# A change to a kernel

A Trainium2 kernel in raw Bass. Each change is traced through the code before it is run; then its result is given, and at the end why.

## The inputs

From the reference program:

~~~python
kernel_name = 'mk_prb_d1_jaxref_r2_6b548a'
_drawn_inputs = setup_inputs
def setup_inputs(seed: int=0):
    np.random.seed(seed)
    _w = jnp.asarray
    def _L0_attn_setup():
        import jax, jax.numpy as jnp
        import numpy as np
        N, B, C = (144, 64, 512)
        H = 16
        P_PER_TASK = 4
        NUM_TASKS = 7
        def _prompt_mask(n, p, num_tasks, dtype):
            P = (num_tasks + 1) * p
            r = jnp.arange(n)[:, None]
            c = jnp.arange(n)[None, :]
            blocked = (c < P) & ~((r < P) & (r >= c // p * p))
            return jnp.where(blocked, -jnp.inf, 0.0).astype(dtype)
        key = jax.random.key(seed)
        k1, k2, k3 = jax.random.split(key, 3)
        x = jax.random.normal(k1, (N, B, C), dtype=jnp.float32)
        Wqkv = jax.random.normal(k2, (3 * C, C), dtype=jnp.float32) * 0.02
        bqkv = jnp.zeros((3 * C,), dtype=jnp.float32)
        Wproj = jax.random.normal(k3, (C, C), dtype=jnp.float32) * 0.02
        bproj = jnp.zeros((C,), dtype=jnp.float32)
        return {'x': x, 'Wqkv': Wqkv, 'bqkv': bqkv, 'Wproj': Wproj, 'bproj': bproj}
    _L0_attn_in = _L0_attn_setup()
    def _L0_ffn_setup():
        import jax, jax.numpy as jnp
        import numpy as np
        FP8_MAX = 448.0
        SCALE = 1.0
        _FP8_DTYPE = getattr(jnp, 'float8_e4m3fn', jnp.float16)
        def quantize_e4m3(t, scale):
            return jnp.clip(t / scale, -FP8_MAX, FP8_MAX).astype(_FP8_DTYPE)
        key = jax.random.key(seed)
        kx, kw = jax.random.split(key)
        B, N, C, F = (8, 2048, 512, 512)
        x = jax.random.normal(kx, (B, N, C), dtype=jnp.float32)
        weight = jax.random.normal(kw, (F, C), dtype=jnp.float32) * 0.02
        bias = jnp.zeros((F,), dtype=jnp.float32)
        return {'x': x, 'weight': weight, 'bias': bias}
    _L0_ffn_in = _L0_ffn_setup()
    _d = {'L0_attn_x': _L0_attn_in['x'], 'L0_attn_Wqkv': _L0_attn_in['Wqkv'], 'L0_attn_bqkv': _L0_attn_in['bqkv'], 'L0_attn_Wproj': _L0_attn_in['Wproj'], 'L0_attn_bproj': _L0_attn_in['bproj'], 'L0_ffn_weight': _L0_ffn_in['weight'], 'L0_ffn_bias': _L0_ffn_in['bias']}
    _x0 = _d['L0_attn_x']
    _d['L0_attn_x'] = jax.random.normal(jax.random.fold_in(jax.random.key(seed), 1), (8, 2048, 512), dtype=_x0.dtype)
    del _x0
    return _d
def setup_inputs(seed=0):
    import zlib
    import numpy as np
    out = dict(_drawn_inputs(seed))
    spreads = {'L0_attn_bqkv': (0.0, 0.1), 'L0_attn_bproj': (0.0, 0.1), 'L0_ffn_bias': (0.0, 0.1)}
    factors = {}
    for name, (base, spread) in spreads.items():
        noise = np.random.default_rng([zlib.crc32(name.encode()), seed]).standard_normal(out[name].shape)
        drawn = base * np.exp(spread * noise) if base else spread * noise
        out[name] = jnp.asarray(drawn.astype(out[name].dtype))
    for name, factor in factors.items():
        out[name] = (out[name] * factor).astype(out[name].dtype)
    return out
~~~

## The kernel

This version passes the check below. Parts that the changes do not touch are left out, as marked.

~~~python
from contextlib import ExitStack
import concourse.bass as bass
from concourse import mybir
F32 = mybir.dt.float32
F16 = mybir.dt.float16
BF16 = mybir.dt.bfloat16
FP8 = mybir.dt.float8e4
I32 = mybir.dt.int32
ALU = mybir.AluOpType
ACT = mybir.ActivationFunctionType
AX_X = mybir.AxisListType.X
AX_XY = mybir.AxisListType.XY
P = 128
N = 8
B = 2048
C = 512
H = 16
D = C // H
KC = C // P
QKV = 3 * C
EPS = 1e-5
PROMPT = 4
TILES = N * B // P
PAIR = 2 * N
QUAD = 4 * C
# ... lines 26 to 28 left out
L_STATS, L_CENTRE, L_NORM, L_KV, L_Q, L_FIRST, L_QK, L_SHIFT, L_SOFT, L_PV, L_SUM, L_RES, L_SPLIT, L_LIN, L_PROJ = \
    1, 2, 3, 4, 5, 7, 8, 9, 10, 11, 12, 12, 13, 14, 15
XT, OT, PRODS = 4, 2, 4
def units_before(n):
    g, r = n // N, n % N
    return UNITS * g + r + max(0, r - 4)
def keys_of(n):
    return PROMPT if n % N < PROMPT else N
def key_units(n):
    return [(units_before(n) + q, 4 * q) for q in range(1 if n % N < PROMPT else 2)]
def heavy_count(i, n):
    return i * N + (n // N) * 4 + max(0, n % N - 3)
def last_unit(n):
    return units_before(n + 1) - 1
def tile_count(i, n):
    return i * PAIR + (n + 1)
def ring_count(i, n, size):
    return i * (PAIR // size) + n // size + 1
def unit_count(i, u):
    return i * (2 * UNITS) + (u + 1)
def after(eng, sem, count):
# ... lines 50 to 64 stand in the diff
    return not isinstance(i, int) or 0 <= i * PAIR + j - lag < TILES
def at(i, j, first_slot):
    return isinstance(i, int) and (i, j) == (0, first_slot)
def run_slots(eng, slot):
    for j in range(PAIR):
        slot(0, j)
    for i in range(1, TILES // PAIR):
        for j in range(PAIR):
# ... lines 73 to 75 left out
def attention_and_fp8_linear(nc, x, Wqkv, bqkv, Wproj, bproj, Wffn, bffn, out):
    x_v = x.rearrange("n (i two b) c -> n i two b c", two=2, b=P)
    out_v = out.rearrange("n (i two b) c -> n i two b c", two=2, b=P)
    with ExitStack() as ctx:
# ... lines 80 to 83 left out
        def sem(name):
            return ctx.enter_context(nc.semaphore(name))
# ... lines 86 to 117 left out
        xT = sb("xT", [P, XT, 2 * KC, P], F16)
        xT8 = sb("xT8", [P, PAIR, KC // 2, P], F16)
        kv = sb("kv", [P, 2 * 2 * N * C], F32)
        k_all = kv[:, 0:2 * N * C].rearrange("p (g m c) -> p g m c", g=2, m=N)
        v_all = kv[:, 2 * N * C:4 * N * C].rearrange("p (g c m) -> p g c m", g=2, m=N)
# ... lines 123 to 131 left out
        probs = sb("probs", [P, 2, H, N], F32)
        prod_pv = sb("prod_pv", [P, PRODS, QUAD], F32)
        o_nat = sb("o_nat", [P, 2, C], F32)
        o16 = sb("o16", [P, 2, 2 * C], F16)
        oT = sb("oT", [P, OT, 2 * KC, P], F16)
# ... lines 137 to 194 left out
        xT_moved = [sem(f"xT_moved{k}") for k in range(XT)]
        xT8_moved = [sem(f"xT8_moved{k}") for k in range(2)]
        oT_moved = [sem(f"oT_moved{k}") for k in range(OT)]
# ... lines 198 to 209 left out
        k_kept, v_kept, lin_rounded = (sem(n) for n in ("k_kept", "v_kept", "lin_rounded"))
# ... lines 211 to 215 left out
        shifted_ready = sem("shifted_ready")
        exps_ready = sem("exps_ready")
        sum_ready = sem("sum_ready")
# ... lines 219 to 224 stand in the diff
        proj_summed = sem("proj_summed")
        proj_scaled = sem("proj_scaled")
        y_ready = sem("y_ready")
        o_turned_sum, late_hi_ready, o_rest_ready, late_lo_ready, minus_ident_ready = (
            sem(n) for n in ("o_turned_sum", "late_hi_ready", "o_rest_ready", "late_lo_ready", "minus_ident_ready"))
        late_shifted, late_p_ready, late_pv_multiplied, late_o_lo_ready, late_y_ready = (
            sem(n) for n in ("late_shifted", "late_p_ready", "late_pv_multiplied", "late_o_lo_ready", "late_y_ready"))
        def late_bank(t):
            return {0: proj_ps, 1: q_ps[0], 2: q_ps[1], 3: q_ps[2]}[(late_turn(t) - 1) % 4] if t >= FIRST_LATE else proj_ps
# ... lines 234 to 240 stand in the diff
            if t >= TILES - 2:
                at = (0, 2 * N * C)[TILES - 1 - t] + q * QUAD
# ... lines 243 to 249 stand in the diff
        KEYS, VALUES, QUERIES, PROJ = range(4)
        w_loaded = (wk_loaded, wv_loaded, wq_loaded, wproj_loaded)
        PART_BANKS = (lin_ps, proj_ps, v_ps, q_ps[0], q_ps[1], q_ps[2], lin_ps, proj_ps,
# ... lines 253 to 255 left out
        TOP_BANKS = (q_ps[3], q_ps[3], lin_ps)
# ... lines 257 to 271 left out
        def _(sp):
# ... lines 273 to 285 left out
            def slot(i, j):
# ... lines 287 to 304 left out
                if live(i, j, L_NORM):
# ... lines 306 to 316 left out
                    sp.dma_start_transpose(xT[:, n % XT, :, :], x16[:, n % 2, :]).then_inc(xT_moved[n % XT], 16)
# ... lines 318 to 335 left out
            def ending():
                sp.wait_ge(x_lo_ready, TILES)
                for t in range(LATE_XS, TILES):
                    sp.dma_start(xn[:, t % 4, :], x_v[t % N, t // PAIR, (t // N) % 2]).then_inc(x_loaded[t % 4], 16)
                def load_residual(t):
                    sp.wait_ge(y_stored[t % 4], 16 * (ring_count(0, t, 4) - 1))
                    sp.dma_start(xs[:, t % 4, :], x_v[t % N, t // PAIR, (t // N) % 2]).then_inc(res_loaded[t % 4], 16)
                def store(t):
                    if t >= FIRST_LATE:
                        sp.wait_ge(late_y_ready, late_turn(t))
# ... lines 346 to 365 stand in the diff
            for k in range(4):
                sp.wait_ge(y_stored[k], 16 * (TILES // 4))
        @block.gpsimd
        def _(pool):
# ... lines 370 to 377 left out
            def split_into_rows(b, rows):
# ... lines 379 to 381 left out
                nc.gpsimd.tensor_tensor(bias_rest, b, hi, ALU.subtract).then_inc(bias_steps, 1)
# ... lines 383 to 385 left out
                nc.gpsimd.tensor_tensor(bias_rest, bias_rest, mid, ALU.subtract).then_inc(bias_steps, 1)
# ... lines 387 to 396 left out
            def scale_out_biases():
                pool.wait_ge(scales_ready, 3)
                pool.wait_ge(out_biases_loaded, 32)
                nc.gpsimd.tensor_tensor(bo_all, bo_all, bffn_all, ALU.add).then_inc(bias_steps, 1)
                pool.wait_ge(bias_steps, 1)
                nc.gpsimd.tensor_scalar(bo_all, bo_all, out_unscale[:, 0:1], 1.0, ALU.mult,
# ... lines 403 to 409 stand in the diff
            def shift(i, n):
                keys = keys_of(n)
                after(pool, max_ready, tile_count(i, n))
                after(pool, exps_ready, tile_count(i, n - 2))
                nc.gpsimd.tensor_tensor(shifted[:, n % 2, :, 0:keys], scores[:, n % 2, :, 0:keys],
                                        row_max[:, n % 2, :].unsqueeze(2).broadcast_to([P, H, keys]),
                                        ALU.subtract).then_inc(shifted_ready, 1)
            def low_half_of_o(i, n):
                after(pool, o_hi_ready, tile_count(i, n))
                nc.gpsimd.tensor_tensor(o16[:, n % 2, C:2 * C], o_nat[:, n % 2, :], o16[:, n % 2, 0:C],
                                        ALU.subtract).then_inc(o_lo_ready, 1)
            def first_key(i, n):
                after(pool, q_copied, heavy_count(i, n))
                after(pool, k_kept, tile_count(i, N * (n // N)))
                after(pool, qk_reduced, unit_count(i, units_before(n - 1)))
                nc.gpsimd.tensor_tensor(prod_qk[:, 0, :], q_first[:, :], k_all[:, (n // N) % 2, 0, :],
                                        ALU.mult).then_inc(first_key_multiplied, 1)
            def add_residual(i, n):
                after(pool, proj_scaled, tile_count(i, n))
                after(pool, res_loaded[n % 4], 16 * ring_count(i, n, 4))
                nc.gpsimd.tensor_tensor(xs[:, n % 4, :], xs[:, n % 4, :], projected[:, :],
                                        ALU.add).then_inc(y_ready, 1)
            def products(i, n, u, m0):
# ... lines 433 to 438 stand in the diff
                nc.gpsimd.tensor_tensor(o, v, p, ALU.mult).then_inc(pv_multiplied, 1)
            def slot(i, j):
                if at(i, j, L_KV):
                    scale_bias(k_bias, bk_loaded, KEYS, k_bias_ready)
                if at(i, j, L_KV + 1):
                    scale_bias(q_bias, bq_loaded, QUERIES, q_bias_ready)
                if at(i, j, 7):
                    scale_out_biases()
                if at(i, j, 9):
# ... lines 448 to 465 left out
                if live(i, j, L_NORM):
                    n = j - L_NORM
                    after(pool, x_hi_q_ready, tile_count(i, n))
                    nc.gpsimd.tensor_tensor(x16[:, n % 2, C:2 * C], xn[:, n % 4, :], x16[:, n % 2, 0:C],
                                            ALU.subtract).then_inc(x_lo_ready, 1)
# ... lines 471 to 478 left out
            def late_products(t, q):
                u = units_before(t) + q
                v = v_all[:, (t // N) % 2, :, 4 * q:4 * q + 4].rearrange("p (h d) m -> p h d m", d=D)
                p = probs[:, t % 2, :, 4 * q:4 * q + 4].unsqueeze(2).broadcast_to([P, H, D, 4])
                o = late_products_place(t, q).rearrange("p (h d m) -> p h d m", d=D, m=4)
                pool.wait_ge(probs_ready, t + 1)
                pool.wait_ge(v_kept, TILES)
                if t >= TILES - 2:
                    pool.wait_ge(qk_multiplied, units_before(TILES - N))
                    pool.wait_ge(first_key_multiplied, heavy_count(0, TILES - N - 1))
                    pool.wait_ge(pv_multiplied, units_before(TILES - N))
                elif u - PRODS < units_before(SUMMED[0]):
                    pool.wait_ge(pv_summed, u - PRODS + 1)
                else:
                    pool.wait_ge(o_turned_sum, u - PRODS - units_before(SUMMED[0]) + 1)
                nc.gpsimd.tensor_tensor(o, v, p, ALU.mult).then_inc(pv_multiplied, 1)
            def ending():
# ... lines 496 to 509 left out
                probabilities(0, t, N)
                late_products(t, 0)
                shift(0, t + 2)
                late_products(t, 1)
                t = TILES - 3
                probabilities(0, t, PROMPT)
                late_products(t, 0)
                t = TILES - 2
# ... lines 518 to 526 stand in the diff
        def _(act):
            def high_parts(first, last):
                for w in range(first, last):
                    hi, _, c, col, what = part_place(w)
                    act.wait_ge(scales_ready, SCALE_OF[what] + 1)
                    act.wait_ge(w_transposed, w + 1)
                    nc.scalar.activation(hi[:, c, col:col + 512], PART_BANKS[w][:, :], ACT.Copy,
# ... lines 534 to 539 stand in the diff
                    act.wait_ge(q_bias_ready, 1)
                    act.wait_ge(banks_opened, 2)
                nc.scalar.activation(q_ps[n % 4][:, :], q_bias[:, :], ACT.Copy).then_inc(q_preset, 1)
            def slot(i, j):
                if at(i, j, L_KV):
# ... lines 545 to 553 left out
                if live(i, j, L_SOFT):
# ... lines 555 to 558 left out
                    nc.scalar.activation(exps[:, n % 4, :, 0:keys], shifted[:, n % 2, :, 0:keys], ACT.Exp,
                                         scale=exp_scale[:, 0:1]).then_inc(exps_ready, 1)
                if live(i, j, L_FIRST) and keys_of(j - L_FIRST) == N:
# ... lines 562 to 564 left out
                    nc.scalar.activation(q_first[:, :], q_ps[n % 4][:, :], ACT.Copy).then_inc(q_copied, 1)
                if live(i, j, L_Q):
                    preset_q(i, j - L_Q)
                if live(i, j, L_CENTRE):
# ... lines 569 to 572 left out
                    nc.scalar.activation(var_eps[:, :], mean_var[:, r, 1:2], ACT.Copy, bias=EPS).then_inc(var_ready, 1)
                    after(act, centred_ready, tile_count(i, n - 1))
                    nc.scalar.activation(minus_mean[:, :], mean_var[:, r, 0:1], ACT.Copy,
                                         scale=-1.0).then_inc(minus_mean_ready, 1)
                if live(i, j, L_SPLIT):
# ... lines 578 to 581 left out
                    nc.scalar.activation(o16[:, n % 2, 0:C], o_nat[:, n % 2, :], ACT.Copy).then_inc(o_hi_ready, 1)
                if live(i, j, L_NORM):
# ... lines 584 to 586 left out
                    nc.scalar.activation(xn[:, n % 4, :], xn[:, n % 4, :], ACT.Copy,
                                         scale=rstd[:, n % 2, :]).then_inc(xn_ready, 1)
# ... lines 589 to 601 left out
                if live(i, j, L_PROJ):
# ... lines 603 to 605 left out
                    nc.scalar.activation(projected[:, :], proj_ps[:, :], ACT.Copy,
                                         scale=out_scale[:, 0:1]).then_inc(proj_scaled, 1)
                if live(i, j, L_LIN):
# ... lines 609 to 611 left out
                    nc.scalar.activation(linear16[:, :], lin_ps[:, :], ACT.Copy).then_inc(lin_rounded, 1)
                    if at(i, j, L_LIN):
                        act.wait_ge(v_bias_projected, 1)
                        act.wait_ge(out_bias_summed, 1)
                    after(act, lin_rounded, tile_count(i, n))
# ... lines 617 to 622 stand in the diff
                    after(act, k_summed, tile_count(i, n))
                    after(act, qk_multiplied, unit_count(i, UNITS * (g - 1) - 1))
                    nc.scalar.activation(k_all[:, g % 2, n % N, :], k_ps[:, :], ACT.Copy).then_inc(k_kept, 1)
# ... lines 626 to 631 stand in the diff
                    n = j - L_KV
                    g = n // N
                    after(act, v_summed, tile_count(i, n))
                    after(act, pv_multiplied, unit_count(i, UNITS * (g - 1) - 1))
                    nc.scalar.activation(v_all[:, g % 2, :, n % N], v_ps[:, :], ACT.Copy).then_inc(v_kept, 1)
            def exponentials(t, shifted_sem, count):
                keys = keys_of(t)
                act.wait_ge(shifted_sem, count)
                act.wait_ge(probs_ready, t - 4 + 1)
                nc.scalar.activation(exps[:, t % 4, :, 0:keys], shifted[:, t % 2, :, 0:keys], ACT.Exp,
                                     scale=exp_scale[:, 0:1]).then_inc(exps_ready, 1)
            def copy_query(t):
# ... lines 644 to 653 stand in the diff
                nc.scalar.activation(projected[:, :], proj_ps[:, :], ACT.Copy,
                                     scale=out_scale[:, 0:1]).then_inc(proj_scaled, 1)
            def round_linear(t):
                act.wait_ge(lin_summed, turn(t))
                act.wait_ge(proj_preset, turn(t) - 1)
                nc.scalar.activation(linear16[:, :], lin_ps[:, :], ACT.Copy).then_inc(lin_rounded, 1)
            def preset_late(t):
                act.wait_ge(lin_rounded, turn(t))
                if t <= FIRST_LATE:
                    act.wait_ge(proj_scaled, t)
                elif late_turn(t) <= 4:
                    act.wait_ge(qk_multiplied, units_before(TILES - 4 + late_turn(t) - 1))
                else:
                    act.wait_ge(late_y_ready, late_turn(t) - 4)
                nc.scalar.activation(late_bank(t)[:, :], linear16[:, :], ACT.Copy,
                                     scale=out_unscale[:, 0:1]).then_inc(proj_preset, 1)
            def high_of_turned(t):
                act.wait_ge(o_turned_sum, summed_turn(t))
                act.wait_ge(q_summed, TILES)
                if t - XT in SUMMED:
                    act.wait_ge(proj_summed, turn(t - XT))
                nc.scalar.activation(late_oT(t)[:, 0:KC, :].rearrange("p c b -> p (c b)"), sum_bank(t)[:, :],
                                     ACT.Copy).then_inc(late_hi_ready, 1)
            def low_of_turned(t):
                act.wait_ge(o_rest_ready, summed_turn(t))
                nc.scalar.activation(late_oT(t)[:, KC:2 * KC, :].rearrange("p c b -> p (c b)"), sum_bank(t)[:, :],
                                     ACT.Copy).then_inc(late_lo_ready, 1)
            def ending():
# ... lines 682 to 688 stand in the diff
                scale_projected(t - 10)
                preset_late(t - 9)
                high_of_turned(t - 7)
                exponentials(t - 4, shifted_ready, t - 3)
                round_linear(t - 8)
                scale_projected(t - 9)
                preset_late(t - 8)
                low_of_turned(t - 7)
                copy_query(t - 1)
                high_of_turned(t - 6)
                round_linear(t - 7)
                preset_late(t - 7)
                exponentials(t - 3, shifted_ready, t - 2)
                low_of_turned(t - 6)
# ... lines 703 to 728 stand in the diff
        def _(pe):
            def turn_parts(first, last):
                for w in range(first, last):
# ... lines 732 to 762 left out
            def split_products(acc, t, w_hi, w_lo, col, first=True):
                parts = [(c, w, c) for c in range(KC) for w in (w_hi, w_lo)] + [(KC + c, w_hi, c) for c in range(KC)]
                for k, (tc, w, c) in enumerate(parts):
                    last = nc.tensor.matmul(acc[:, :], t[:, tc, :], w[:, c, col:col + 512],
# ... lines 767 to 774 left out
            def slot(i, j):
# ... lines 776 to 790 left out
                if live(i, j, L_PROJ):
# ... lines 792 to 797 left out
                    split_products(proj_ps, oT[:, n % OT, :, :], wproj_hi, wproj_lo, 0, first=False).then_inc(proj_summed, 1)
                if live(i, j, L_LIN) and not live(i, j, L_PROJ):
                    wait_for_lin(i, j)
                if live(i, j, L_LIN):
                    n = j - L_LIN
                    x8_pairs = xT8[:, n % PAIR, :, :].bitcast(FP8).rearrange("p j (t e) -> p j t e", e=2)
                    for c in range(KC):
                        last = nc.tensor.matmul(lin_ps[:, :], x8_pairs[:, c // 2, :, c % 2], wffn_q[:, c, :],
                                                start=c == 0, stop=c == KC - 1)
                    last.then_inc(lin_summed, 1)
                if live(i, j, L_KV):
# ... lines 809 to 812 left out
                    split_products(k_ps, t, wqkv_hi, wqkv_lo, C, first=False).then_inc(k_summed, 1)
# ... lines 814 to 823 left out
                if live(i, j, L_Q):
                    n = j - L_Q
                    after(pe, q_preset, tile_count(i, n))
                    split_products(q_ps[n % 4], xT[:, n % XT, :, :], wqkv_hi, wqkv_lo, 0,
                                   first=False).then_inc(q_summed, 1)
                if at(i, j, L_Q):
                    turn_tops(2)
                    spread_scale(2)
            def late_linear(t):
                pe.wait_ge(xT8_moved[t % 2], 16 * ring_count(0, t, 2))
                pe.wait_ge(lin_rounded, turn(t) - 1)
                x8_pairs = xT8[:, t % PAIR, :, :].bitcast(FP8).rearrange("p j (t e) -> p j t e", e=2)
                for c in range(KC):
                    last = nc.tensor.matmul(lin_ps[:, :], x8_pairs[:, c // 2, :, c % 2], wffn_q[:, c, :],
# ... lines 838 to 847 stand in the diff
                        pe.wait_ge(k_kept, TILES)
                        pe.wait_ge(v_kept, TILES)
                units = len(key_units(t))
                of_key = late_products_place(t, q).rearrange("p (c m) -> p m c", m=4)
                for c in range(KC):
                    for m in range(4):
                        last = nc.tensor.matmul(sum_bank(t)[:, c * P:(c + 1) * P], of_key[:, m, c * P:(c + 1) * P],
                                                ident[:, :], start=q == 0 and c == 0 and m == 0, stop=False,
                                                is_transpose=True, skip_group_check=True)
                if q == units - 1:
                    last.then_inc(o_turned_sum, 1)
            def rest(t):
                pe.wait_ge(minus_ident_ready, 1)
                pe.wait_ge(late_hi_ready, summed_turn(t))
                nc.tensor.matmul(sum_bank(t)[:, :], minus_ident, late_oT(t)[:, 0:KC, :].rearrange("p c b -> p (c b)"),
                                 start=False, stop=True, skip_group_check=True).then_inc(o_rest_ready, 1)
            def late_projection(t):
                acc = proj_ps if t < IN_TURN[0] else late_bank(t)
                o = late_oT(t)
                pe.wait_ge(proj_preset, t + 1 if t < IN_TURN[0] else turn(t))
# ... lines 868 to 874 stand in the diff
                                         skip_group_check=True)
                if t in SUMMED:
                    pe.wait_ge(late_lo_ready, summed_turn(t))
                for c in range(KC):
                    last = nc.tensor.matmul(acc[:, :], o[:, KC + c, :], wproj_hi[:, c, 0:C], start=False,
                                            stop=c == KC - 1, skip_group_check=True)
                last.then_inc(proj_summed, 1)
            def ending():
# ... lines 883 to 891 left out
                late_projection(t - 8)
                rest(t - 6)
                late_projection(t - 7)
                late_linear(t - 6)
                sum_unit(t - 5, 0)
                late_projection(t - 6)
                late_linear(t - 5)
                rest(t - 5)
                late_projection(t - 5)
# ... lines 901 to 920 stand in the diff
        def _(dve):
            def largest_of_rows(what):
                part = amax_part[:, what:what + 1]
                dve.wait_ge(w_loaded[what], 16)
                step = nc.vector.tensor_reduce(part, whole(what), AX_X, ALU.max, apply_absolute_value=True)
                if what in (VALUES, PROJ):
                    step.then_inc(amax_parts, 1)
                    return
                step.then_inc(amax_steps, 1)
# ... lines 930 to 940 left out
            def scale_of(s):
# ... lines 942 to 951 left out
                nc.vector.tensor_scalar(scale_row[:, 0:1].bitcast(I32), exponent[:, :], -1.0, 259.0 * 2 ** 23,
                                        ALU.mult, ALU.add).then_inc(scale_steps, 1)
                nc.vector.tensor_scalar(scale_row[:, 1:2].bitcast(I32), exponent[:, :], 5.0 * 2 ** 23, None,
                                        ALU.subtract).then_inc(scale_steps, 1)
                dve.wait_ge(scale_steps, done + 5)
                nc.vector.tensor_copy(scale_row16[:, :], scale_row[:, :]).then_inc(scale_row_ready, 1)
            def keep_scale(s):
                dve.wait_ge(scale_spread, s + 1)
                step = nc.vector.tensor_copy(scales[:, s, :], TOP_BANKS[s][:, 2 * P:2 * P + 2])
# ... lines 961 to 1007 left out
            def slot(i, j):
# ... lines 1009 to 1038 left out
                if at(i, j, 7):
                    dve.wait_ge(q_half_ready, 1)
                    dve.wait_ge(small_ready, 2)
                    nc.vector.scalar_tensor_tensor(out=q_apart, in0=q_half_small, scalar=-2.0, in1=q_small,
                                                   op0=ALU.mult, op1=ALU.add).then_inc(wffn_halved, 1)
                    dve.wait_ge(wffn_halved, 2)
                    for e in range(2):
                        of_pair = lambda t: t.rearrange("p (q n e) -> p q e n", e=2, n=P)[:, :, e, :]
                        nc.vector.scalar_tensor_tensor(out=wffn_16.rearrange("p (q e n) -> p q e n", e=2, n=P)[:, :, e, :],
                                                       in0=of_pair(q_half), scalar=2.0, in1=of_pair(q_apart),
                                                       op0=ALU.mult, op1=ALU.add).then_inc(wffn_joined, 1)
# ... lines 1050 to 1055 left out
                    nc.vector.scalar_tensor_tensor(out=oT[:, 0, KC:2 * KC, :], in0=v_bias,
                                                   scalar=scale_at(VALUES), in1=oT[:, 0, 0:KC, :],
                                                   op0=ALU.mult, op1=ALU.subtract).then_inc(v_bias_split, 1)
                if at(i, j, 9):
                    dve.wait_ge(v_bias_projected, 1)
                    dve.wait_ge(out_biases_scaled, 1)
                    nc.vector.tensor_tensor(bo_all, proj_ps[:, :], bo_all, ALU.add).then_inc(out_bias_summed, 1)
                if live(i, j, L_STATS):
                    n = j - L_STATS
                    after(dve, x_loaded[n % 4], 16 * ring_count(i, n, 4))
# ... lines 1066 to 1068 left out
                    after(dve, stats_ready, tile_count(i, n))
                if live(i, j, L_SUM):
                    n = j - L_SUM
# ... lines 1072 to 1077 stand in the diff
                                            AX_XY, ALU.add).then_inc(pv_summed, units)
                if live(i, j, L_STATS):
                    n = j - L_STATS
                    nc.vector.bn_aggr(mean_var[:, n % 2, :], stats[:, :]).then_inc(mean_var_ready, 1)
                if live(i, j, L_QK):
                    n = j - L_QK
                    scores_of_unit(i, n, *key_units(n)[0])
                if live(i, j, L_SOFT):
                    softmax_sum(i, j - L_SOFT)
                if live(i, j, L_QK):
                    n = j - L_QK
                    keys = keys_of(n)
                    for u, m0 in key_units(n)[1:]:
                        scores_of_unit(i, n, u, m0)
                    largest_scores(i, n)
            def second_probabilities(t):
                dve.wait_ge(inv_ready, t + 1)
                dve.wait_ge(qk_multiplied, units_before(TILES))
                nc.vector.tensor_tensor(second_p(t), exps[:, t % 4, :, 4:N],
                                        inv_sum[:, t % 4, :].unsqueeze(2).broadcast_to([P, H, 4]),
                                        ALU.mult).then_inc(late_p_ready, 1)
            def second_products(t):
# ... lines 1100 to 1106 stand in the diff
                    dve.wait_ge(pv_multiplied, units_before(TILES - N))
                else:
                    dve.wait_ge(o_turned_sum, summed_turn(TILES - 5))
                nc.vector.tensor_tensor(o, v, p, ALU.mult).then_inc(late_pv_multiplied, 1)
            def late_sum(t):
                dve.wait_ge(proj_summed, turn(t))
                if t >= LATE_XS:
                    dve.wait_ge(x_loaded[t % 4], 16 * (TILES // 4 + 1))
                else:
# ... lines 1116 to 1121 stand in the diff
                    scores_of_unit(0, t, *key_units(t)[0])
                    softmax_sum(0, t - 2)
                    scores_of_unit(0, t, *key_units(t)[1])
# ... lines 1125 to 1128 left out
                nc.vector.tensor_tensor(shifted[:, t % 2, :, :], scores[:, t % 2, :, :],
                                        row_max[:, t % 2, :].unsqueeze(2).broadcast_to([P, H, N]),
                                        ALU.subtract).then_inc(late_shifted, 1)
                softmax_sum(0, t - 1)
                second_probabilities(t - 2)
# ... lines 1134 to 1155 stand in the diff
_INS = ['L0_attn_x', 'L0_attn_Wqkv', 'L0_attn_bqkv', 'L0_attn_Wproj', 'L0_attn_bproj', 'L0_ffn_weight', 'L0_ffn_bias']
def kernel(**inputs):
    import numpy as np
# ... lines 1159 to 1171 left out
~~~

## The check

Each version is built for the chip and then run in the instruction-level simulator with its race detector on. The run must end, and the outputs must be finite and agree with the reference within bounds. A version can fail by a data race, a semaphore race, a deadlock, NaN or inf, wrong values, a read of memory that it has not written, or a refusal by the build. The simulator fills memory that was never written with NaN and refuses most reads of bytes that still belong to an earlier tile.

## Change 1, to the kernel above

~~~diff
--- before.py
+++ after.py
@@ -50,15 +50,17 @@
     if not isinstance(count, int) or count > 0:
         eng.wait_ge(sem, count)
 ENDING = TILES + 5
-SUMMED = (TILES - 7, TILES - 6, TILES - 5, TILES - 3, TILES - 2, TILES - 1)
-SHARED = TILES - 3
-IN_TURN = (TILES - 9, TILES - 8, TILES - 7, TILES - 6, TILES - 5, TILES - 3, TILES - 2, TILES - 4, TILES - 1)
+SUMMED = (TILES - 7, TILES - 6, TILES - 5, TILES - 3, TILES - 1)
+SHARED = (TILES - 3, TILES - 2)
+IN_TURN = (TILES - 9, TILES - 8, TILES - 7, TILES - 6, TILES - 5, TILES - 3, TILES - 4, TILES - 1, TILES - 2)
 FIRST_LATE = TILES - 8
 LATE_XS = TILES - 4
 def turn(t):
     return IN_TURN[0] + 1 + IN_TURN.index(t)
 def late_turn(t):
     return IN_TURN.index(t)
+def tile(i, n):
+    return i * PAIR + n
 def summed_turn(t):
     return SUMMED.index(t) + 1
 def live(i, j, lag):
@@ -219,6 +221,7 @@
         inv_ready = sem("inv_ready")
         probs_ready = sem("probs_ready")
         pv_multiplied = sem("pv_multiplied")
+        last_key_multiplied = sem("last_key_multiplied")
         pv_summed = sem("pv_summed")
         o_hi_ready = sem("o_hi_ready")
         o_lo_ready = sem("o_lo_ready")
@@ -234,7 +237,9 @@
         def sum_bank(t):
             return (k_ps, v_ps)[(summed_turn(t) - 1) % 2]
         def late_oT(t):
-            return xT[:, t % XT, :, :] if t in SUMMED else oT[:, t % OT, :, :]
+            return xT[:, t % XT, :, :] if t in SUMMED or t == TILES - 2 else oT[:, t % OT, :, :]
+        def late_half(t):
+            return (1 if t == TILES - 2 else t) % 2
         def late_xs(t):
             return xn[:, t % 4, :] if t >= LATE_XS else xs[:, t % 4, :]
         def late_products_place(t, q):
@@ -243,7 +248,7 @@
                 return kv[:, at:at + QUAD]
             return prod_pv[:, (units_before(t) + q) % PRODS, :]
         def second_p(t):
-            at = 4 * H * (t - SHARED)
+            at = 4 * H * SHARED.index(t)
             return q_ps[3][:, at:at + 4 * H].rearrange("p (h m) -> p h m", m=4)
         minus_ident = x16[:, 0, 0:P]
         banks = (lin_ps, proj_ps, k_ps, v_ps, *q_ps)
@@ -346,20 +351,22 @@
                     else:
                         sp.wait_ge(y_ready, t + 1)
                     sp.dma_start(out_v[t % N, t // PAIR, (t // N) % 2], late_xs(t)).then_inc(y_stored[t % 4], 16)
-                def turn_o(t, count, sem_lo):
+                def turn_o(t, count, sem_lo, place_free):
                     sp.wait_ge(sem_lo, count)
-                    sp.wait_ge(proj_summed, t - OT + 1)
-                    sp.dma_start_transpose(oT[:, t % OT, :, :], o16[:, t % 2, :]).then_inc(oT_moved[t % OT], 16)
+                    sp.wait_ge(proj_summed, place_free)
+                    sp.dma_start_transpose(late_oT(t), o16[:, late_half(t), :]).then_inc(oT_moved[late_half(t)], 16)
                 load_residual(TILES - 7)
-                turn_o(TILES - 8, TILES - 7, o_lo_ready)
+                turn_o(TILES - 8, TILES - 7, o_lo_ready, TILES - 9)
                 store(TILES - 10)
                 load_residual(TILES - 6)
                 store(TILES - 9)
                 load_residual(TILES - 5)
                 store(TILES - 8)
                 store(TILES - 7)
-                turn_o(TILES - 4, 1, late_o_lo_ready)
-                for t in IN_TURN[3:]:
+                turn_o(TILES - 4, 1, late_o_lo_ready, turn(TILES - 6))
+                store(TILES - 6)
+                turn_o(TILES - 2, 2, late_o_lo_ready, turn(TILES - 6))
+                for t in IN_TURN[4:]:
                     store(t)
             run_slots(sp, slot)
             ending()
@@ -403,7 +410,11 @@
                                         ALU.mult).then_inc(out_biases_scaled, 1)
             def probabilities(i, n, keys):
                 after(pool, inv_ready, tile_count(i, n))
-                after(pool, pv_multiplied, unit_count(i, last_unit(n - 2)))
+                if tile(i, n) == TILES - 1:
+                    pool.wait_ge(pv_multiplied, units_before(n - 2) + 1)
+                else:
+                    after(pool, pv_multiplied, unit_count(i, last_unit(n - 2)))
+                after(pool, last_key_multiplied, min(heavy_count(i, n - 2), heavy_count(0, TILES - N - 1)))
                 nc.gpsimd.tensor_tensor(probs[:, n % 2, :, 0:keys], exps[:, n % 4, :, 0:keys],
                                         inv_sum[:, n % 4, :].unsqueeze(2).broadcast_to([P, H, keys]),
                                         ALU.mult).then_inc(probs_ready, 1)
@@ -433,6 +444,8 @@
                 v = v_all[:, (n // N) % 2, :, m0:m0 + 4].rearrange("p (h d) m -> p h d m", d=D)
                 p = probs[:, n % 2, :, m0:m0 + 4].unsqueeze(2).broadcast_to([P, H, D, 4])
                 o = prod_pv[:, u % PRODS, :].rearrange("p (h d m) -> p h d m", d=D, m=4)
+                if m0:
+                    v, p, o = v[:, :, :, 0:3], p[:, :, :, 0:3], o[:, :, :, 0:3]
                 after(pool, probs_ready, tile_count(i, n))
                 after(pool, v_kept, tile_count(i, N * (n // N) + m0 + 3))
                 after(pool, pv_summed, unit_count(i, u - PRODS))
@@ -518,9 +531,9 @@
                 probabilities(0, t, PROMPT)
                 late_products(t, 0)
                 t = TILES - 1
-                pool.wait_ge(pv_multiplied, units_before(TILES - 3) + 1)
-                probabilities(0, t, PROMPT)
+                probabilities(0, t, N)
                 late_products(t, 0)
+                late_products(t, 1)
             run_slots(pool, slot)
             ending()
         @block.scalar
@@ -534,6 +547,17 @@
                                          scale=scale_at(what)).then_inc(w_hi_ready, 1)
             def preset_k():
                 nc.scalar.activation(k_ps[:, :], k_bias[:, :], ACT.Copy).then_inc(k_preset, 1)
+            def last_key_products(i, n, first, last):
+                u = key_units(n)[1][0]
+                after(act, probs_ready, tile_count(i, n))
+                after(act, v_kept, tile_count(i, N * (n // N) + N - 1))
+                after(act, pv_summed, unit_count(i, u - PRODS))
+                for h in range(first, last):
+                    step = nc.scalar.activation(prod_pv[:, u % PRODS, :].rearrange("p (c m) -> p c m", m=4)[:, h * D:(h + 1) * D, 3],
+                                                v_all[:, (n // N) % 2, h * D:(h + 1) * D, N - 1], ACT.Copy,
+                                                scale=probs[:, n % 2, h, N - 1:N])
+                if last == H:
+                    step.then_inc(last_key_multiplied, 1)
             def preset_q(i, n):
                 after(act, qk_multiplied, unit_count(i, last_unit(n - 4)))
                 if i * PAIR + n == 0:
@@ -617,6 +641,8 @@
                     after(act, proj_scaled, tile_count(i, n - 1))
                     nc.scalar.activation(proj_ps[:, :], linear16[:, :], ACT.Copy,
                                          scale=out_unscale[:, 0:1]).then_inc(proj_preset, 1)
+                if live(i, j, L_PV) and keys_of(j - L_PV) == N:
+                    last_key_products(i, j - L_PV, 0, H // 2)
                 if live(i, j, L_KV):
                     n = j - L_KV
                     g = n // N
@@ -626,6 +652,8 @@
                 if live(i, j, L_KV) and live(i, j + 1, L_KV):
                     after(act, k_kept, tile_count(i, j - L_KV))
                     preset_k()
+                if live(i, j, L_PV) and keys_of(j - L_PV) == N:
+                    last_key_products(i, j - L_PV, H // 2, H)
                 if at(i, j, L_KV):
                     high_parts(2 * KC, 3 * KC)
                 if live(i, j, L_KV):
@@ -644,10 +672,11 @@
                 act.wait_ge(q_summed, t + 1)
                 act.wait_ge(first_key_multiplied, heavy_count(0, t - 1))
                 nc.scalar.activation(q_first[:, :], q_ps[t % 4][:, :], ACT.Copy).then_inc(q_copied, 1)
-            def split_o(t, summed):
+            def split_o(t, summed, turned):
+                h = late_half(t)
                 act.wait_ge(pv_summed, summed)
-                act.wait_ge(oT_moved[t % OT], 16 * (t // OT) if t < SUMMED[0] else 16 * (t // OT - 1))
-                nc.scalar.activation(o16[:, t % 2, 0:C], o_nat[:, t % 2, :], ACT.Copy).then_inc(o_hi_ready, 1)
+                act.wait_ge(oT_moved[h], 16 * turned)
+                nc.scalar.activation(o16[:, h, 0:C], o_nat[:, h, :], ACT.Copy).then_inc(o_hi_ready, 1)
             def scale_projected(t):
                 act.wait_ge(proj_summed, t + 1)
                 act.wait_ge(y_ready, t)
@@ -682,7 +711,7 @@
                 t = TILES
                 exponentials(t - 5, shifted_ready, t - 4)
                 copy_query(t - 2)
-                split_o(t - 8, units_before(t - 7))
+                split_o(t - 8, units_before(t - 7), t // OT - 4)
                 act.wait_ge(xT_moved[(t - 2) % XT], 16 * ring_count(0, t - 2, XT))
                 nc.scalar.activation(minus_ident, ident[:, :], ACT.Copy, scale=-1.0).then_inc(minus_ident_ready, 1)
                 round_linear(t - 9)
@@ -703,26 +732,25 @@
                 round_linear(t - 6)
                 preset_late(t - 6)
                 high_of_turned(t - 5)
+                exponentials(t - 2, shifted_ready, t - 1)
                 round_linear(t - 5)
                 preset_late(t - 5)
                 low_of_turned(t - 5)
-                exponentials(t - 2, shifted_ready, t - 1)
+                exponentials(t - 1, late_shifted, 1)
                 round_linear(t - 3)
-                exponentials(t - 1, late_shifted, 1)
                 preset_late(t - 3)
                 high_of_turned(t - 3)
-                split_o(t - 4, units_before(t - 7) + 2)
+                round_linear(t - 4)
                 low_of_turned(t - 3)
-                round_linear(t - 2)
-                preset_late(t - 2)
-                high_of_turned(t - 2)
-                low_of_turned(t - 2)
-                round_linear(t - 4)
+                split_o(t - 4, units_before(t - 7) + 2, t // OT - 3)
                 preset_late(t - 4)
                 high_of_turned(t - 1)
                 round_linear(t - 1)
+                low_of_turned(t - 1)
                 preset_late(t - 1)
-                low_of_turned(t - 1)
+                split_o(t - 2, units_before(t - 7) + 4, t // OT - 4)
+                round_linear(t - 2)
+                preset_late(t - 2)
             run_slots(act, slot)
             ending()
         @block.tensor
@@ -838,10 +866,11 @@
                                             start=c == 0, stop=c == KC - 1)
                 last.then_inc(lin_summed, 1)
             def sum_unit(t, q):
-                if q == 1:
-                    pe.wait_ge(late_pv_multiplied, t - SHARED + 1)
+                if q == 1 and t in SHARED:
+                    pe.wait_ge(late_pv_multiplied, SHARED.index(t) + 1)
                 else:
-                    pe.wait_ge(pv_multiplied, units_before(min(t, SHARED)) + max(t - SHARED, 0) + 1)
+                    pe.wait_ge(pv_multiplied, units_before(t) + q + 1 - sum(s < t for s in SHARED))
+                if q == 0:
                     if summed_turn(t) > 2:
                         pe.wait_ge(late_lo_ready, summed_turn(t) - 2)
                     else:
@@ -868,7 +897,8 @@
                 nc.tensor.matmul(acc[:, :], ones[:, :], out_bias_rows[:, :], start=False, stop=False,
                                  skip_group_check=True)
                 if t not in SUMMED:
-                    pe.wait_ge(oT_moved[t % OT], 16 * (ring_count(0, t, OT) if t < SUMMED[0] else t // OT))
+                    pe.wait_ge(oT_moved[late_half(t)], 16 * {TILES - 4: TILES // OT - 2, TILES - 2: TILES // OT - 3}.get(
+                        t, ring_count(0, t, OT)))
                 for c in range(KC):
                     for w in (wproj_hi, wproj_lo):
                         nc.tensor.matmul(acc[:, :], o[:, c, :], w[:, c, 0:C], start=False, stop=False,
@@ -901,20 +931,17 @@
                 late_linear(t - 3)
                 sum_unit(t - 3, 0)
                 sum_unit(t - 3, 1)
+                late_linear(t - 4)
                 rest(t - 3)
+                late_projection(t - 3)
+                sum_unit(t - 1, 0)
+                sum_unit(t - 1, 1)
+                late_linear(t - 1)
+                rest(t - 1)
+                late_projection(t - 4)
                 late_linear(t - 2)
-                late_projection(t - 3)
-                sum_unit(t - 2, 0)
-                sum_unit(t - 2, 1)
-                rest(t - 2)
-                late_linear(t - 4)
-                sum_unit(t - 1, 0)
+                late_projection(t - 1)
                 late_projection(t - 2)
-                sum_unit(t - 1, 1)
-                rest(t - 1)
-                late_linear(t - 1)
-                late_projection(t - 4)
-                late_projection(t - 1)
             run_slots(pe, slot)
             ending()
         @block.vector
@@ -1072,6 +1099,8 @@
                     units = len(key_units(n))
                     place = units_before(n) % PRODS
                     after(dve, pv_multiplied, unit_count(i, last_unit(n)))
+                    if units == 2:
+                        after(dve, last_key_multiplied, heavy_count(i, n))
                     after(dve, o_lo_ready, tile_count(i, n - 2))
                     nc.vector.tensor_reduce(o_nat[:, n % 2, :],
                                             prod_pv[:, place:place + units, :].rearrange("p q (c m) -> p c q m", m=4),
@@ -1100,7 +1129,7 @@
                 v = v_all[:, (t // N) % 2, :, 4:N].rearrange("p (h d) m -> p h d m", d=D)
                 p = second_p(t).unsqueeze(2).broadcast_to([P, H, D, 4])
                 o = late_products_place(t, 1).rearrange("p (h d m) -> p h d m", d=D, m=4)
-                dve.wait_ge(late_p_ready, t - SHARED + 1)
+                dve.wait_ge(late_p_ready, SHARED.index(t) + 1)
                 dve.wait_ge(v_kept, TILES)
                 if t >= TILES - 2:
                     dve.wait_ge(first_key_multiplied, heavy_count(0, TILES - N - 1))
@@ -1116,6 +1145,22 @@
                     dve.wait_ge(res_loaded[t % 4], 16 * ring_count(0, t, 4))
                 nc.vector.scalar_tensor_tensor(out=late_xs(t), in0=late_bank(t)[:, :], scalar=out_scale[:, 0:1],
                                                in1=late_xs(t), op0=ALU.mult, op1=ALU.add).then_inc(late_y_ready, 1)
+            def sum_keys(t):
+                if t in SHARED:
+                    dve.wait_ge(late_pv_multiplied, SHARED.index(t) + 1)
+                    dve.wait_ge(pv_multiplied, units_before(t))
+                else:
+                    dve.wait_ge(pv_multiplied, units_before(t + 1))
+                    dve.wait_ge(o_lo_ready, TILES - 7)
+                both = (prod_pv[:, units_before(t) % PRODS:units_before(t) % PRODS + 2, :] if t not in SHARED else
+                        kv[:, 2 * N * C:2 * N * C + 2 * QUAD].rearrange("p (q x) -> p q x", q=2))
+                nc.vector.tensor_reduce(o_nat[:, late_half(t), :], both.rearrange("p q (c m) -> p c q m", m=4),
+                                        AX_XY, ALU.add).then_inc(pv_summed, 2)
+            def low_half_of_o(t):
+                h = late_half(t)
+                dve.wait_ge(o_hi_ready, {TILES - 4: TILES - 6, TILES - 2: TILES - 5}[t])
+                nc.vector.tensor_tensor(o16[:, h, C:2 * C], o_nat[:, h, :], o16[:, h, 0:C],
+                                        ALU.subtract).then_inc(late_o_lo_ready, 1)
             def ending():
                 for t in range(TILES - 3, TILES):
                     dve.wait_ge(q_copied, heavy_count(0, t))
@@ -1134,22 +1179,16 @@
                 second_products(t - 2)
                 late_sum(t - 7)
                 softmax_sum(0, t)
-                t = TILES - 4
-                dve.wait_ge(pv_multiplied, units_before(t + 1))
-                dve.wait_ge(o_lo_ready, TILES - 7)
-                place = units_before(t) % PRODS
-                nc.vector.tensor_reduce(o_nat[:, t % 2, :],
-                                        prod_pv[:, place:place + 2, :].rearrange("p q (c m) -> p c q m", m=4),
-                                        AX_XY, ALU.add).then_inc(pv_summed, 2)
+                sum_keys(TILES - 4)
                 late_sum(TILES - 7)
                 second_probabilities(TILES - 2)
                 second_products(TILES - 2)
-                dve.wait_ge(o_hi_ready, TILES - 6)
-                nc.vector.tensor_tensor(o16[:, t % 2, C:2 * C], o_nat[:, t % 2, :], o16[:, t % 2, 0:C],
-                                        ALU.subtract).then_inc(late_o_lo_ready, 1)
-                second_probabilities(TILES - 1)
-                second_products(TILES - 1)
-                for t in IN_TURN[3:]:
+                low_half_of_o(TILES - 4)
+                late_sum(TILES - 6)
+                sum_keys(TILES - 2)
+                late_sum(TILES - 5)
+                low_half_of_o(TILES - 2)
+                for t in IN_TURN[5:]:
                     late_sum(t)
             run_slots(dve, slot)
             ending()
~~~

### Trace

1. Hunks in order.
- Constants: `SUMMED` loses tile 126, `SHARED` becomes (125, 126), `IN_TURN` ends 125, 124, 127, 126; new `tile`.
- New semaphore `last_key_multiplied`.
- `late_oT`: 126 goes to xT. `late_half`: 126 uses half 1 of o16 and o_nat. `second_p` is indexed by `SHARED.index`.
- SP: `turn_o` takes a place count; stores are reordered.
- Pool: `probabilities` waits change; the second unit multiplies three keys; 127 gets both units.
- ACT: `last_key_products`, `split_o`, ending order.
- PE: `sum_unit` waits, `late_projection` wait, ending order.
- DVE: a `last_key_multiplied` wait, `sum_keys`, `low_half_of_o`, ending order.

2. Numbers. TILES = 128, PAIR = 16, and a group of 8 tiles has 12 units. `units_before`: 119 → 178, 120 → 180, 121 → 181, 124 → 184, 125 → 186, 126 → 188, 127 → 190. `turn`: 119 → 120, 120 → 121, 121 → 122, 122 → 123, 123 → 124, 125 → 125, 124 → 126, 127 → 127, 126 → 128. `heavy_count(0, 119)` = 56 + 4 = 60.

3. Split of the fourth key. Pool writes `o[:, :, :, 0:3]` and ACT writes `[:, h * D:(h + 1) * D, 3]` of the same `prod_pv[:, u % PRODS, :]`. Together they cover m = 0..3 for all 16 × 32 columns, in disjoint words. Could ACT write before the old unit is summed? `after(act, pv_summed, unit_count(i, u - PRODS))`: tile 4 has u = 5 and waits for 2; tile 119 has u = 179 and waits for 176. Both are right, and Pool holds the same wait.

4. Inputs of the ACT products. `probs_ready` covers the probability and `v_kept` up to key 7 covers the value. Scale `probs[:, n % 2, h, N - 1:N]` is [P,1], a pointer operand of the kind the Trainium skill's ScalarE page allows. Input and output are [P,32], strided in SBUF.

5. Only the last head increments. Can DVE read earlier heads unfinished? The Trainium skill's PSUM page calls ScalarE a strict FIFO queue, and its rule puts the increment on the producing engine instruction; head 15 is last in that queue. It does not spell out completion for a run of ACT instructions, so some doubt stays. DVE waits `last_key_multiplied` at `heavy_count(i, n)` and also `pv_multiplied` before the sum.

6. Reuse after ACT's reads. Probs slot: `min(heavy_count(i, n - 2), 60)`; at i = 1, n = -11 (tile 5), n - 2 is tile 3, giving 8 - 8 + 0 = 0, correct. From tile 121 on it is 60, which every heavy slot up to 119 supplies. v_all group half 0 is overwritten by tile 126's products: Pool has waited 60 at `probabilities` for 121 and later tiles, and DVE waited for 119's count at its sum. ACT's own rewrite of v_all comes later in its queue, behind its `pv_summed` wait for the DVE sum, which itself waited `last_key_multiplied`.

7. Can ACT block the steady slots? It waits in slot j for probabilities of j - 11. Their inverse sum is from the SOFT stage of slot j - 1, and the ACT work Pool visibly needs (q_copied, o_hi, proj_scaled) stands earlier in ACT's slot. Pool's slot body is partly left out, so its inner order is not visible. `pv_summed` needed for u - 4 belongs to tile n - 2 at the latest, summed in slot j - 1. No cycle shows.

8. Pool counts at the end. Tile 124 brings pv_multiplied to 186, 125's unit 0 to 187, 126's to 188, 127's to 189 and 190. `probabilities` of 127 waits `units_before(125) + 1` = 187, the last Pool read of slot 1. `sum_unit(125, 0)` waits 187; `sum_unit(127, 0)` waits 190 + 1 - 2 = 189 and q = 1 waits 190. `sum_unit(123, 0)` waits 184. All agree.

9. Tile 127 unit 1 now lands from Pool in kv columns 2048..4095, in k_all group half 0. Readers of that half are the DVE scores and Pool's own first keys of group 14; `qk_multiplied` at 180 and `first_key_multiplied` at 60 guard it. The probabilities now have `N` keys, so columns 4..7 are written.

10. Tile 126's sum: `kv[:, 2 * N * C:2 * N * C + 2 * QUAD]` is 8192..12287, exactly where `late_products_place(126, q)` puts its units. Waits are late_pv_multiplied 2 and pv_multiplied 188. o_nat half 1 last held 119; DVE's earlier o_lo_ready wait of 121 covers its readers. pv_summed goes 181, 183 (124), 185 (126), matching the `+ 2` and `+ 4` in `split_o`.

11. o16 and transposes. oT_moved[0] counts 60 even tiles to 118, then 120 makes 61 and 124 makes 62. `split_o` uses 60, 61 and, for half 1, 60 odd tiles; PE waits 62 for 124 and 61 for 126. o_hi_ready is 122 after 124 and 123 after 126, as `low_half_of_o` asks. Destination of 126 is xT[2], last read by 122's projection; `turn(TILES - 6)` = 123 is that projection.

12. Banks. `late_bank`: 125 proj_ps, 124 q_ps[0], 127 q_ps[1], 126 q_ps[2]. `preset_late` waits late_y_ready 1, 2, 3, 4, and DVE sums in the order 120, 121, 122, 123, 125, 124, 127, 126. sum_bank of 127 is k_ps, last 123's; the `q == 0` branch waits late_lo_ready 3. Unit 1 follows on PE after unit 0's wait.

13. Ending order for a cycle. ACT reaches exponentials(126) after high_of_turned(123), which needs Pool's 184 and PE; DVE is then at softmax of 126. exponentials(127) precedes preset_late(124), so softmax 127 does not wait on itself. round_linear(124) needs late_linear(124), which PE places before rest(125); low_of_turned(125) then follows rest(125). split_o(124) needs sum_keys(124), earlier on DVE.

14. Later half: low_half(124) lets SP turn 124; store(122) needs late_sum(122), next on DVE. PE runs projection 125, sums 127, linear 127, rest 127, projection 124. ACT runs high, round, low of 127, then preset 127 (late_y_ready 3, done). split_o(126) needs sum_keys(126), which needs late_pv_multiplied 2 and pv_multiplied 188. round_linear(126) needs late_linear(126), after projection 124. preset_late(126) needs late_sum(123), which does not depend on it. The chain ends.

15. Linear counts: round_linear order 125, 124, 127, 126 matches turns 125..128 on PE and ACT; each `proj_preset` wait of turn - 1 is met by the preset before it. SP stores `IN_TURN[4:]` after 122, so all 128 are stored once.

16. Weighing: no fault found. The riskiest access is ACT's strided write into prod_pv beside Pool's, closed by `after(dve, last_key_multiplied, heavy_count(i, n))` and the pv_summed wait. Remaining doubt lies in the single increment for sixteen heads and in slot lines left out. The forecast is a pass.

Verdict before the run: it passes the check (chance of passing: 85 in 100).

### Result

The version passed the check. It also gave the right result on a Trainium2 chip.

## Why change 1 passed

A near version deadlocked:

~~~text
DeadlockException: Deadlock detected!
simulate(): machine quiescent with 6 timeline(s) still parked — deadlock:
  Core 0: PL is stuck at I-5859 (TensorTensor, kernel.py:418): last_key_multiplied (Sem194) is 60 and must be >= 61. Everything found on this core that adds to it has run; ACT I-12454 (Activation, kernel.py:556) is the last in program order.
  Core 0: SP is stuck at I-2685 (EventSemaphore, just before kernel.py:357): late_o_lo_ready (Sem209) is 1 and must be >= 2. DVE I-24457 (TensorTensor, kernel.py:1162) would add 1, but comes 4 instructions after I-24451, where DVE is stuck.
[cut]
~~~

From that version to this one:

~~~diff
--- before.py
+++ after.py
@@ -415,5 +415,5 @@
                 else:
                     after(pool, pv_multiplied, unit_count(i, last_unit(n - 2)))
-                after(pool, last_key_multiplied, heavy_count(i, n - 2))
+                after(pool, last_key_multiplied, min(heavy_count(i, n - 2), heavy_count(0, TILES - N - 1)))
                 nc.gpsimd.tensor_tensor(probs[:, n % 2, :, 0:keys], exps[:, n % 4, :, 0:keys],
                                         inv_sum[:, n % 4, :].unsqueeze(2).broadcast_to([P, H, keys]),
~~~

The easiest place to break is the new wait in `probabilities`. Only `last_key_products` adds to `last_key_multiplied`, once per heavy tile, and ACT's `ending` never calls it. Tile 119 is the last heavy tile it serves, so the semaphore stops at `heavy_count(0, 119)` = 56 + 4 = 60. For tiles 124 to 127 the fourth key of the second unit is multiplied by `late_products` on Pool or `second_products` on DVE.

The near version waited for `heavy_count(i, n - 2)`. For tile 125 that is `heavy_count(0, 123)` = 60, but for tile 126 it is `heavy_count(0, 124)` = 60 + 1 = 61. The message shows this: Pool stands at a TensorTensor with the semaphore at 60, needing 61, and everything that adds has run.

DVE is then likely held in `sum_keys(126)`, whose wait for 188 needs `late_products(126, 0)` behind Pool's stop; SP's `turn_o(TILES - 2, 2, ...)` sees 1 instead of 2.

`min(..., heavy_count(0, TILES - N - 1))` caps the wait at 60. Tile 126 still overwrites probs slot 0 safely, since ACT never reads tile 124's probabilities and the `pv_multiplied` wait for 186 covers Pool's own reads. The deciding rule, that a wait cannot exceed its increments, comes from the code and the message.

The trace in hindsight. The forecast was right. Step 6 decided it: it recounts the cap as 60, supplied by the heavy tiles up to 119, though it does not say that tile 126 would otherwise ask for 61. Recounted: 186, 187, 188 and 190 products in step 8, columns 8192 to 12287 in step 10, transposes 62 and 61 in step 11, and the bank order in step 12.

Step 7 rested on left-out slot lines, and step 5 left open whether one increment can stand for sixteen heads. The simulator run found no race or hang there, and the chip gave the right result; that bears out both for this kernel, without proving a general rule for completion within ACT's queue.

To carry over. When part of the work moves to another engine behind a new semaphore, compare the largest count any wait asks for, in the ending too, with the increments actually issued. Where the ending does that work elsewhere, check that the wait is capped and that another wait orders those reads.
